# A change to a kernel

A Trainium2 kernel in raw Bass. Each change is traced through the code before it is run; then its result is given, and at the end why.

## The inputs

From the reference program:

~~~python
kernel_name = 'mk_decoder_preln_d1_seqx_r4_af5c03'
~~~

The reference program's inputs, by name, type and shape:

~~~text
x: float32 [8, 256, 512]
ctx_2048: float32 [8, 256, 512]
L0_attn_Wq: float32 [512, 512]
L0_attn_Wkv: float32 [512, 512]
L0_attn_Wo: float32 [512, 512]
L0_attn_bo: float32 [512]
L0_xattn_ssm_kernel: float32 [32, 512]
L0_xattn_D: float32 [32]
L0_ffn_gate_w: float32 [64, 512]
L0_ffn_e_bias: float32 [64]
L0_ffn_w1: float32 [64, 256, 512]
L0_ffn_w2: float32 [64, 512, 256]
L0_ffn_shared_up_w: float32 [1024, 512]
L0_ffn_shared_down_w: float32 [512, 1024]
~~~

## The kernel

This version passes the check below. Parts that the changes do not touch are left out, as marked.

~~~python
import numpy as np
from contextlib import ExitStack
import concourse.bass as bass
from concourse import mybir
P = 128
B, S, D = 8, 256, 512
T = B * S
NT = T // P
DC = D // P
H, KVH, HD = 16, 8, 32
NEG = -1e9
WIN, GLOB = 128, 64
PAIRS = B // 2
QB = 3
SH, SD = 32, 8
NPAIR = 36
E, K, NG, TKG, CAP, I = 64, 6, 8, 4, 128, 256
SHD = 1024
ROWS = T + P
XW = D + E
EPS = 1e-5
TILES3 = list(range(1, NT, 2)) + list(range(0, NT, 2))
NBANK = 8
class Fills:
    def __init__(self, before, names, times=1):
        self.before, self.at, per = list(before), {}, [0] * NBANK
        for name, bank in names:
            assert name not in self.at, name
            self.at[name] = (bank, per[bank])
            per[bank] += 1
        self.per = per
        self.after = [a + times * b for a, b in zip(before, per)]
    def bank(self, name):
        return self.at[name][0]
    def free(self, name, i=0):
        bank, n = self.at[name]
        return (self.before[bank] + n + 1) + i * self.per[bank]
    def drained(self, name, i=0):
        return self.free(name, i) + 1
    def all_drained(self, bank):
        return self.after[bank] + 1
    def filled(self, name, i=0):
        bank, n = self.at[name]
        return (self.before[bank] + n + 1) + i * self.per[bank]
def program(nc, a, out):
    f32, u32 = mybir.dt.float32, mybir.dt.uint32
    ALU, ACT, AX = mybir.AluOpType, mybir.ActivationFunctionType, mybir.AxisListType
    V, G, A, TE = nc.vector, nc.gpsimd, nc.scalar, nc.tensor
    ds = bass.ds
    toep = nc.dram_tensor("toeplitz_rows", (SH, P + D), f32, kind="Internal").ap()
    xrows = nc.dram_tensor("token_rows", (ROWS, XW), f32, kind="Internal").ap()
    ctx = ExitStack()
    with ctx:
        def sb(name, shape, dt=f32):
            return ctx.enter_context(nc.sbuf_tensor(name, shape, dt))
        def sem(name):
            return ctx.enter_context(nc.semaphore(name))
        X = sb("residual", [P, NT, D])
        QT2 = sb("features_T", [P, DC, T])
        x3T = QT2
        ident = sb("ident", [P, P])
# ... lines 62 to 76 left out
        AREA = 34400
        arena = sb("arena", [P, AREA])
        place = [0]
        def carve(shape, at=None, rows=P):
            n = int(np.prod(shape))
            if at is not None:
                place[0] = at
            v = arena[0:rows, place[0]:place[0] + n]
            place[0] += n
            assert place[0] <= AREA, place[0]
            if len(shape) > 1:
                names = "abcde"[:len(shape)]
                v = v.rearrange(f"p ({' '.join(names)}) -> p {' '.join(names)}",
                                **{c: s for c, s in zip(names, shape)})
            return v
        wq = carve([DC, D], at=0)
        wkv = carve([DC, D])
        wo = carve([DC, D])
# ... lines 95 to 105 left out
        vlo = carve([2, D // 2])
        vkey = carve([2, QB, D // 2])
        prob = carve([2, KVH, QB, P])
        pT = carve([KVH, QB, P])
        negmax = carve([2, KVH, QB])
        rowsum = carve([2, KVH, QB])
        rinv = carve([2, KVH, QB])
        inv_s = carve([64])
        asum = carve([4])
        edec = carve([4])
        cgate = carve([3])
        spare = QT2[:].rearrange("p c t -> p (c t)")
        kbd = spare[:, 0:3072].rearrange("p (b c g t) -> p b c g t", b=2, c=2, g=4)
        tq = spare[:, 3072:3072 + 3 * D].rearrange("p (m d) -> p m d", m=3)
        tk = spare[:, 3072 + 3 * D:3072 + 9 * D // 2].rearrange("p (m d) -> p m d", m=3)
        osb = spare[:, 5376:6912].rearrange("p (b q d) -> p b q d", b=2, q=QB)
        oT = carve([2, 4, S])
        NTR = 4
        tring = carve([NTR, D], at=0)
        cring = carve([NTR, DC * B, 12])
        O2 = carve([DC, B, S])
        kvb = carve([NTR, DC * B, NPAIR], at=11904)
# ... lines 128 to 132 left out
        NW = 4
# ... lines 134 to 139 left out
        NX = 4
        x3 = carve([NX, D], at=0)
        W = carve([NT, E], at=9216)
# ... lines 143 to 161 left out
        UE = 8
# ... lines 163 to 169 left out
        ps = ctx.enter_context(nc.psum_tensor("ps", [P, NBANK, 512], f32))
        full = [sem(f"bank{k}_filled") for k in range(NBANK)]
        empt = [sem(f"bank{k}_drained") for k in range(NBANK)]
# ... lines 173 to 184 left out
        asum_ready = sem("asum_ready")
        edec_ready = sem("edec_ready")
        cgate_ready = sem("cgate_ready")
        tq_ready = sem("rope_cos_part_ready")
        rope_ready = sem("rope_ready")
        max_ready = sem("row_max_ready")
        prob_ready = sem("prob_ready")
        stats2_ready = sem("ln2_stats_ready")
        rstd2_ready = sem("ln2_rstd_ready")
        xl2_ready = sem("xl2_ready")
        head_loaded = [sem(f"head_slot{k}_loaded") for k in range(NTR)]
        kv_ready = sem("kv_products_ready")
        qx_ready = sem("q_cyclic_ready")
# ... lines 198 to 226 left out
        turn = [0]
        def rot(*fills):
            for f in fills:
                names.append((f, turn[0] % NBANK))
                turn[0] += 1
        def scores(b, c):
            rot(*[("s", b, c, q) for q in range(QB)])
        def prepared_fills(part):
            rot(*{"xT": [("xT", u) for u in range(4)],
                  "qk": [(f, m) for m in range(3) for f in "qk"],
                  "kqT": [(f, m) for m in range(3) for f in ("kT", "qT")]}[part])
        def pair_fills(more):
# ... lines 239 to 243 left out
            if more:
                prepared_fills("xT")
            rot(*[("pT", 0, 1, q) for q in range(QB)])
            scores(1, 1)
            if more:
                prepared_fills("qk")
            rot(*[("pv", 0, q) for q in range(QB)])
            rot(*[("pT", 1, 0, q) for q in range(QB)])
            rot(*[("pT", 1, 1, q) for q in range(QB)])
            rot(("mean", 0), *[("oT", 0, c) for c in range(2)])
            if more:
                prepared_fills("kqT")
            rot(*[("pv", 1, q) for q in range(QB)])
            rot(("mean", 1), ("wo", 0, 0), *[("oT", 1, c) for c in range(2)])
            rot(("wo", 0, 1), ("wo", 1, 0), ("wo", 1, 1))
        for part in ("xT", "qk", "kqT"):
            prepared_fills(part)
        FA0 = Fills([0] * NBANK, names)
        names = []
        pair_fills(True)
        FA = Fills(FA0.after, names, PAIRS - 1)
        names = []
        pair_fills(False)
        FA1 = Fills(FA.after, names)
        FQ = Fills(FA1.after, [(("x2T", t), 4 + t % 4) for t in range(NT)])
# ... lines 269 to 272 left out
        FC = Fills(FQ.after, names)
# ... lines 274 to 277 left out
        FS = Fills(FC.after, names)
        FE = Fills(FS.after, [(("xgT", s), s % 2) for s in range(UE)] + [(("h", s), 2 + s % 2) for s in range(UE)]
# ... lines 280 to 283 left out
        def _(sp):
# ... lines 285 to 300 left out
            sp.dma_start(toep[:], kpad[:]).then_inc(toep_written, 16)
            sp.wait_ge(full[FA1.bank(("vlo",))], FA1.filled(("vlo",)))
            sp.wait_ge(toep_written, 16)
            toep_v = bass.AP(toep.tensor, 1, [[P + D, SH], [1, P], [1, D]])
# ... lines 305 to 325 left out
        def _(pool):
# ... lines 327 to 333 left out
            G.drain()
            G.affine_select(out=ident[:], in_=ident[:], compare_op=ALU.not_equal, fill=1.0, base=0,
                            pattern=[[-1, P]], channel_multiplier=1).then_inc(consts_ready, 1)
            def ln1_rstd(i):
                pool.wait_ge(stats_ready, i + 1)
                G.tensor_tensor(rstd1[:], rstd1[:], minus_half[:, 0:4], ALU.pow).then_inc(rstd_ready, 1)
            def prepare(F, n, i):
                pool.wait_ge(xln_ready, i * 4 + 4)
                G.tensor_tensor(X[:, ds(i * 4, 4), :], X[:, ds(i * 4, 4), :],
                                bo.unsqueeze(1).broadcast_to((P, 4, D)), ALU.add).then_inc(bo_added, 1)
                for m in range(3):
                    cos = rope[:, min(m, 1), 0, :]
                    for f in "kq":
                        pool.wait_ge(empt[F.bank((f, m))], F.drained((f, m), n))
                    G.tensor_tensor(tk[:, m, :].rearrange("p (h d) -> p h d", d=HD),
                                    ks[:, m, :].rearrange("p (h d) -> p h d", d=HD),
                                    cos.unsqueeze(1).broadcast_to((P, KVH, HD)), ALU.mult)
                    G.tensor_tensor(tq[:, m, :].rearrange("p (h d) -> p h d", d=HD),
                                    qs[:, m, :].rearrange("p (h d) -> p h d", d=HD),
                                    cos.unsqueeze(1).broadcast_to((P, H, HD)), ALU.mult).then_inc(tq_ready, 1)
            ln1_rstd(0)
            pool.wait_ge(tables_loaded, 16 * 4)
            prepare(FA0, 0, 0)
            pool.wait_ge(small_loaded, 32)
            G.tensor_tensor(kpad[:, P:P + 1], kpad[:, P:P + 1], dcol[:], ALU.add).then_inc(pad_ready, 1)
            with pool.Fori(0, PAIRS - 1) as i:
                ln1_rstd(i + 1)
                prepare(FA, i, i + 1)
            def pair_products(s, i):
                pool.wait_ge(head_loaded[s], i * 32 + 32)
                pool.wait_ge(conv_filled[s], i + 1)
                c = cring[:, s, :, :]
                G.tensor_tensor(kvb[:, s, :, 0:32].rearrange("p m (d i) -> p m d i", d=4),
                                c[:, :, 0:SD].unsqueeze(2).broadcast_to((P, DC * B, 4, SD)),
                                bass.AP(c.tensor, c.offset, [list(c.ap[0]), [12, DC * B], [1, 4], [1, SD]]),
                                ALU.mult)
                G.tensor_tensor(kvb[:, s, :, 32:36], c[:, :, 0:4], c[:, :, 4:8], ALU.mult).then_inc(kv_ready, 1)
            def half_sums(s, i):
                pool.wait_ge(conv_used[s], i + 2)
                pv = prodb[:, s % 2, 2 * B:, :, :].rearrange("p m j k -> p (m j) k")
                G.tensor_tensor(halfsum[:, s % 2].rearrange("p m j k -> p (m j) k"), pv[:, :, 0:4], pv[:, :, 4:8],
                                ALU.add).then_inc(half_ready, 1)
# ... lines 376 to 409 left out
            def gather(s):
                pool.indirect_dma_start(xg[:, s, :], None, xrows, bass.IndirectOffsetOnAxis(ap=idxg[:, s:s + 1], axis=0))\
                    .then_inc(xg_loaded[s], 16)
            def scatter(s, i, before):
                pool.wait_ge(y_ready[s % 2], i * (UE // 2) + (s // 2 + 2))
                if before is not None:
                    pool.wait_ge(added, before)
                    pool.sem_inc(scatter_landed, 1)
                pool.indirect_dma_start(out, bass.IndirectOffsetOnAxis(ap=idxs[:, s % 2:s % 2 + 1], axis=0),
                                        ysb[:, s % 2, :], None, compute_op=ALU.add).then_inc(added, 16)
            def scatter_tile(i):
                pool.wait_ge(tile_ready, i + 2)
                pool.wait_ge(added, i * (16 * (UE + 1)) + 16 * UE)
                pool.sem_inc(scatter_landed, 1)
                pool.indirect_dma_start(out, bass.IndirectOffsetOnAxis(ap=idxt[:, 0:1], axis=0),
                                        ytile, None, compute_op=ALU.add).then_inc(added, 16)
# ... lines 426 to 440 left out
        def _(act):
            def load(dst, name, s):
                act.dma_start(dst, a[name]).then_inc(s, 16)
            load(wq, "wq", w_loaded)
            load(wkv, "wkv", w_loaded)
# ... lines 446 to 450 left out
            load(dcol[:], "skip", small_loaded)
            def evacuate(fills, name, i, dst, src, scale=None):
                bank = fills.bank(name)
                act.wait_ge(full[bank], fills.filled(name, i))
                kw = {} if scale is None else {"scale": scale}
                A.activation(dst, src, ACT.Copy, **kw).then_inc(empt[bank], 1)
            def quad(bank, rows=P):
                return ps[0:rows, bank, :].rearrange("p (c t) -> p c t", c=4)
            def exps(b, c, i):
                for q in range(QB):
                    act.wait_ge(max_ready, i * 12 + ((2 * b + c) * QB + q + 1))
                    for k in range(4 * c, 4 * c + 4):
                        ins = A.activation(prob[:, b, k, q, :], prob[:, b, k, q, :], ACT.Exp,
                                           bias=negmax[:, b, k, q:q + 1], scale=1.0,
                                           accum_out=rowsum[:, b, k, q:q + 1])
                    ins.then_inc(prob_ready, 1)
            def probs_T(F, n, b, c):
                for q in (0, 2):
                    name = ("pT", b, c, q)
                    evacuate(F, name, n, pT[:, 4 * c:4 * c + 4, q, :], quad(F.bank(name)))
            def attended_T(F, n, b):
                for c in range(2):
                    name = ("oT", b, c)
                    evacuate(F, name, n,
                             oT[:, b, 2 * c:2 * c + 2, 64:S].rearrange("p r (q t) -> p q r t", q=QB),
                             ps[:, F.bank(name), 0:3 * P].rearrange("p (q r t) -> p q r t", q=QB, r=2))
            def gate_exps(i):
                act.wait_ge(asum_ready, i + 1)
                A.activation(edec, asum, ACT.Exp, scale=-1.0).then_inc(edec_ready, 1)
            def tokens_T(F, n):
                for u in range(4):
                    name = ("xT", u)
                    src = quad(F.bank(name))
                    if u == 2:
                        act.wait_ge(full[F.bank(name)], F.filled(name, n))
                        A.activation(xlnT[:, :, 1, 64:P], src[:, :, 0:64], ACT.Copy)
                        A.activation(xlnT[:, :, 1, 0:64], src[:, :, 64:P], ACT.Copy).then_inc(empt[F.bank(name)], 1)
                    else:
                        evacuate(F, name, n, xlnT[:, :, {0: 0, 1: 2, 3: 3}[u], :], src)
            def lower_v(F, n):
                bank = F.bank(("vlo",))
                act.wait_ge(full[bank], F.filled(("vlo",), n))
                A.activation(vlo, ps[:, bank, :].rearrange("p (b d) -> p b d", b=2), ACT.Copy)
                for b in range(2):
                    rows = slice(64, P) if b == 0 else slice(0, 64)
                    for q in (1, 2):
                        ins = A.activation(vkey[0:64, b, q, :], ps[rows, bank, b * 256:(b + 1) * 256], ACT.Copy)
                ins.then_inc(empt[bank], 1)
            def qk(F, n, i):
                act.wait_ge(cgate_ready, i + 1)
                for m in range(3):
                    evacuate(F, ("q", m), n, qs[:, m, :], ps[:, F.bank(("q", m)), :], scale=cgate[:, m:m + 1])
                    evacuate(F, ("k", m), n, ks[:, m, :], ps[:, F.bank(("k", m)), 0:D // 2])
            def qk_T(F, n):
                bank = F.bank(("kT", 0))
                act.wait_ge(full[bank], F.filled(("kT", 0), n))
                for g in range(4):
                    rows = slice(32 * g, 32 * g + 32)
                    ins = A.activation(kbd[rows, :, :, g, 0:64],
                                       ps[rows, bank, 0:2 * P].rearrange("p (c b t) -> p b c t", c=2, b=2), ACT.Copy)
                ins.then_inc(empt[bank], 1)
                for m in range(3):
                    evacuate(F, ("qT", m), n, qT[:, m, :, :, :].rearrange("p n k t -> p k n t"),
                             quad(F.bank(("qT", m))).rearrange("p k (n t) -> p k n t", n=2))
            def attention(F, n, i, more):
                exps(0, 0, i)
                exps(0, 1, i)
                lower_v(F, n)
                probs_T(F, n, 0, 0)
                if more:
                    tokens_T(F, n)
                probs_T(F, n, 0, 1)
                exps(1, 0, i)
                if more:
                    gate_exps(i + 1)
                exps(1, 1, i)
                if more:
                    qk(F, n, i + 1)
                probs_T(F, n, 1, 0)
                probs_T(F, n, 1, 1)
                attended_T(F, n, 0)
                if more:
                    qk_T(F, n)
                attended_T(F, n, 1)
            tokens_T(FA0, 0)
            gate_exps(0)
            qk(FA0, 0, 0)
            qk_T(FA0, 0)
            with act.Fori(0, PAIRS - 1) as i:
                attention(FA, i, i, True)
# ... lines 541 to 551 left out
            with act.Fori(0, SH // NTR) as i:
                for s in range(NTR):
                    h = i * NTR + s
                    act.wait_ge(conv_used[s], i + 1)
                    A.activation(qx[:, s, :, 0:SD], qv[:, :, ds(h * SD, SD)], ACT.Copy)
                    A.activation(qx[:, s, :, SD:12], qv[:, :, ds(h * SD, 4)], ACT.Copy).then_inc(qx_ready, 1)
            for t in range(0, NT, 2):
                evacuate(FC, ("o", t), 0, oeven[:, t // 2, :], ps[:, FC.bank(("o", t)), :])
# ... lines 560 to 562 left out
            for k in range(2):
                act.wait_ge(full[2 + k], FC.filled(("logit", k)))
                A.activation(t1[:, 8 * k:8 * k + 8, :], ps[:, 2 + k, :].rearrange("p (t e) -> p t e", e=E),
                             ACT.Exp, scale=-1.0).then_inc(empt[2 + k], 1)
            out_v = out[0:T, :].rearrange("(t p) d -> p t d", p=P)
            act.dma_start(out_v[:, NT // 2:, :], X[:, NT // 2:, :]).then_inc(out_written, 16)
            for k in range(NX):
                act.wait_ge(x3_written[k], 16 * (NT // NX))
            for c in range(2):
                for j in range(SHD // P):
# ... lines 573 to 578 left out
            with act.Fori(0, E // UE) as i:
                for s in range(UE):
                    evacuate(FE, ("xgT", s), i, xgT[:, s % 2, :, :], quad(FE.bank(("xgT", s))))
                    if s in (2, 4):
                        k = s // 2 - 1
                        if k == 0:
                            act.wait_ge(empt[7], FE.free(("tile_dn",), i))
                        act.wait_ge(full[6], FE.filled(("tile_up", k), i))
                        A.activation(htile[:, 4 * k:4 * k + 4, :].rearrange("p j t -> p (j t)"), ps[:, 6, :], ACT.Relu).then_inc(empt[6], 1)
                    bank = FE.bank(("h", s))
                    act.wait_ge(full[bank], FE.filled(("h", s), i))
                    act.wait_ge(hsq_ready, i * UE + max(s, 1))
                    A.activation(hrel[:, s % 2, :, :].rearrange("p c t -> p (c t)"), ps[:, bank, 0:2 * P], ACT.Relu)\
                     .then_inc(empt[bank], 1)
        @block.vector
        def _(dve):
            def heads(v):
                return v.rearrange("p (h d) -> p h d", d=HD)
            def scores_out(F, n, b, c):
                for q in range(QB + 1):
                    if q < QB:
                        bank = F.bank(("s", b, c, q))
                        dve.wait_ge(full[bank], F.filled(("s", b, c, q), n))
                        V.scalar_tensor_tensor(prob[:, b, 4 * c:4 * c + 4, q, :],
                                               ps[:, bank, :].rearrange("p (g t) -> p g t", g=4),
                                               1.0 / np.sqrt(HD).astype(np.float32).item(),
                                               bias[:, 4 * c:4 * c + 4, q, :],
                                               op0=ALU.mult, op1=ALU.add).then_inc(empt[bank], 1)
                    if q:
                        dve.wait_ge(empt[F.bank(("s", b, c, q - 1))], F.drained(("s", b, c, q - 1), n))
                        V.tensor_reduce(negmax[:, b, 4 * c:4 * c + 4, q - 1], prob[:, b, 4 * c:4 * c + 4, q - 1, :],
                                        axis=AX.X, op=ALU.max, negate=True).then_inc(max_ready, 1)
            def probs_T(F, n, b, c):
                name = ("pT", b, c, 1)
                bank = F.bank(name)
                dve.wait_ge(full[bank], F.filled(name, n))
                V.tensor_copy(pT[:, 4 * c:4 * c + 4, 1, :], ps[:, bank, :].rearrange("p (g t) -> p g t", g=4))\
                 .then_inc(empt[bank], 1)
            def inverse_sums(b, i):
                dve.wait_ge(prob_ready, i * 12 + (2 * b + 2) * QB)
                V.reciprocal(rinv[:, b, :, :], rowsum[:, b, :, :])
                V.drain()
            def attended(F, n, b):
                for q in range(QB):
                    bank = F.bank(("pv", b, q))
                    dve.wait_ge(full[bank], F.filled(("pv", b, q), n))
                    V.tensor_tensor(heads(osb[:, b, q, :]), heads(ps[:, bank, 0:D // 2]),
                                    rinv[:, b, :, q:q + 1].broadcast_to((P, KVH, HD)), ALU.mult)\
                     .then_inc(empt[bank], 1)
            def mean_rows(F, n, b):
                bank = F.bank(("mean", b))
                dve.wait_ge(full[bank], F.filled(("mean", b), n))
                V.tensor_copy(oT[:, b, :, 0:64].rearrange("p (c r) t -> p c r t", c=2),
                              ps[:, bank, 0:P].rearrange("p (c t) -> p c t", c=2).unsqueeze(2)
                              .broadcast_to((P, 2, 2, 64))).then_inc(empt[bank], 1)
            def project(F, n, b, h, i):
                bank = F.bank(("wo", b, h))
                if b == 0 and h == 0:
                    dve.wait_ge(bo_added, i + 1)
                dve.wait_ge(full[bank], F.filled(("wo", b, h), n))
                xt = X[:, ds(i * 4 + (2 * b + h), 1), :].rearrange("p t d -> p (t d)")
                V.tensor_tensor(xt, xt, ps[:, bank, :], ALU.add).then_inc(empt[bank], 1)
            def ln2_stats(F, n, b, h, i):
                bank = F.bank(("wo", b, h))
                dve.wait_ge(empt[bank], F.drained(("wo", b, h), n))
                V.bn_stats(stats[:, ds(i * 4 + (2 * b + h), 1), :].rearrange("p t d -> p (t d)"),
                           X[:, ds(i * 4 + (2 * b + h), 1), :].rearrange("p t d -> p (t d)"))
            def ln1_stats(i):
                dve.wait_ge(x_loaded, i * 16 + 32)
                for u in range(4):
                    V.bn_stats(stats1[:, u, :], X[:, ds(i * 4 + u, 1), :].rearrange("p t d -> p (t d)"))
                V.drain()
                for u in range(4):
                    V.bn_aggr(meanvar1[:, u, :], stats1[:, u, :])
                V.drain()
                V.tensor_scalar(rstd1[:], meanvar1[:, :, 1], EPS, None, ALU.add).then_inc(stats_ready, 1)
            def ln1(i):
                dve.wait_ge(rstd_ready, i + 1)
                for u in range(4):
                    V.tensor_scalar(xln[:, u, :], X[:, ds(i * 4 + u, 1), :].rearrange("p t d -> p (t d)"),
                                    meanvar1[:, u, 0:1], rstd1[:, u:u + 1], ALU.subtract, ALU.mult)\
                     .then_inc(xln_ready, 1)
            def gate_sums():
                V.drain()
                V.tensor_reduce(asum, xln, axis=AX.X, op=ALU.add, apply_absolute_value=True).then_inc(asum_ready, 1)
            def query_gate(i):
                dve.wait_ge(edec_ready, i + 1)
                V.tensor_scalar(edec, edec, 1.0, None, ALU.add)
                V.drain()
                V.reciprocal(cgate[0:64, 0:1], edec[64:P, 0:1])
                V.reciprocal(cgate[64:P, 0:1], edec[64:P, 2:3])
                V.reciprocal(cgate[:, 1:2], edec[:, 1:2])
                V.reciprocal(cgate[:, 2:3], edec[:, 3:4]).then_inc(cgate_ready, 1)
            def upper_v(F, n):
                bank = F.bank(("vhi",))
                dve.wait_ge(full[bank], F.filled(("vhi",), n))
                v = ps[:, bank, :].rearrange("p (b d) -> p b d", b=2)
                V.tensor_copy(vkey[:, :, 0, :], v)
                V.tensor_copy(vkey[64:P, :, 1, :], v[64:P])
                V.tensor_copy(vkey[64:P, :, 2, :], v[0:64]).then_inc(empt[bank], 1)
            def rotate(F, n, m, i):
                sin = rope[:, min(m, 1), 1, :]
                for f in "kq":
                    dve.wait_ge(empt[F.bank((f, m))], F.drained((f, m), n))
                for src, dst, heads_of in ((ks, kr, KVH), (qs, qr, H)):
                    for lo, hi in ((0, 16), (16, 0)):
                        V.tensor_tensor(heads(dst[:, m, :])[:, :, lo:lo + 16], heads(src[:, m, :])[:, :, hi:hi + 16],
                                        sin[:, lo:lo + 16].unsqueeze(1).broadcast_to((P, heads_of, 16)), ALU.mult)
                V.drain()
                dve.wait_ge(tq_ready, i * 3 + m + 1)
                V.tensor_tensor(kr[:, m, :], kr[:, m, :], tk[:, m, :], ALU.add)
                V.tensor_tensor(qr[:, m, :], qr[:, m, :], tq[:, m, :], ALU.add).then_inc(rope_ready, 1)
            def upper_keys(F, n):
                for b in range(2):
                    name = ("kT", 1 + b)
                    bank = F.bank(name)
                    dve.wait_ge(full[bank], F.filled(name, n))
                    for g in range(4):
                        rows = slice(32 * g, 32 * g + 32)
                        ins = V.tensor_copy(kbd[rows, b, :, g, 64:192],
                                            ps[rows, bank, 0:2 * P].rearrange("p (c t) -> p c t", c=2))
                    ins.then_inc(empt[bank], 1)
            def attention(F, n, i, more):
                scores_out(F, n, 0, 0)
                scores_out(F, n, 0, 1)
                if more:
                    ln1_stats(i + 1)
                upper_v(F, n)
                if more:
                    ln1(i + 1)
                probs_T(F, n, 0, 0)
                scores_out(F, n, 1, 0)
                if more:
                    gate_sums()
                probs_T(F, n, 0, 1)
                scores_out(F, n, 1, 1)
                inverse_sums(0, i)
                if more:
                    query_gate(i + 1)
                    for m in range(3):
                        rotate(F, n, m, i + 1)
                attended(F, n, 0)
                probs_T(F, n, 1, 0)
                probs_T(F, n, 1, 1)
                mean_rows(F, n, 0)
                if more:
                    upper_keys(F, n)
                inverse_sums(1, i)
                attended(F, n, 1)
                mean_rows(F, n, 1)
                tiles = ((0, 0), (0, 1), (1, 0), (1, 1))
                for k in range(4):
                    project(F, n, *tiles[k], i)
                    if k:
                        ln2_stats(F, n, *tiles[k - 1], i)
                ln2_stats(F, n, 1, 1, i)
# ... lines 735 to 751 left out
            for t in range(NT):
                if t >= 4:
                    dve.wait_ge(full[FQ.bank(("x2T", t - 4))], FQ.filled(("x2T", t - 4)))
                V.tensor_scalar(xl2[:, t % 4, :], X[:, t, :], meanvar[:, t, 0:1], rstd[:, t:t + 1],
                                ALU.subtract, ALU.mult).then_inc(xl2_ready, 1)
# ... lines 757 to 773 left out
            def head_sums(s, i):
                dve.wait_ge(conv_used[s], i + 2)
                o = O2.rearrange("p l b s -> p (l b) s")[:, :, ds((i * NTR + s) * SD, SD)]
                V.tensor_reduce(o[:, 0:2 * B, :], prodb[:, s % 2, 0:2 * B], axis=AX.X, op=ALU.add)
                dve.wait_ge(half_ready, i * NTR + s + 1)
                V.tensor_reduce(o[:, 2 * B:, :], halfsum[:, s % 2], axis=AX.X, op=ALU.add).then_inc(conv_done, 1)
# ... lines 780 to 790 left out
            def ln3_stats(t):
                if t % 2:
                    dve.wait_ge(empt[FC.bank(("o", t))], FC.drained(("o", t)))
                else:
                    dve.wait_ge(even_added, t // 2 + 1)
                V.bn_stats(stats[:, t, :], X[:, t, :])
            def ln3_variances(tiles):
                V.drain()
                for t in tiles:
                    V.bn_aggr(meanvar[:, t, :], stats[:, t, :])
                V.drain()
                g = tiles[0]
                V.tensor_scalar(rstd[:].rearrange("p (k g) -> p g k", g=2)[:, g, :],
                                meanvar[:].rearrange("p (k g) s -> p g k s", g=2)[:, g, :, 1], EPS, None,
                                ALU.add).then_inc(stats3_ready, 1)
# ... lines 806 to 934 left out
            def best_keys(dst, src, rounds=range(CAP // 8)):
                for r in rounds:
                    V.max(dst[:, 8 * r:8 * r + 8], src)
                    V.drain()
                    if r < CAP // 8 - 1:
                        V.match_replace(src, dst[:, 8 * r:8 * r + 8], src, 0.0)
                        V.drain()
            def shared_out(c, j):
                bank = FS.bank(("dn", c, j))
                dve.wait_ge(full[bank], FS.filled(("dn", c, j)))
                V.tensor_tensor(X[:, 4 * c + j, :], X[:, 4 * c + j, :], ps[:, bank, :], ALU.add)\
                 .then_inc(empt[bank], 1)
# ... lines 947 to 971 left out
            def hidden_squared(s, i):
                bank = FE.bank(("h", s))
                dve.wait_ge(empt[bank], FE.drained(("h", s), i))
                V.tensor_tensor(hsq[:, s % 2, :, :], hrel[:, s % 2, :, :], hrel[:, s % 2, :, :], ALU.mult)\
                 .then_inc(hsq_ready, 1)
# ... lines 977 to 1004 left out
        def _(pe):
            def fill(fills, name, i=0):
                bank = fills.bank(name)
                pe.wait_ge(empt[bank], fills.free(name, i))
                return bank
            def wait_drained(F, n, names, then):
                latest = {}
                for name in names:
                    bank, turn = F.at[name]
                    if bank not in latest or turn > F.at[latest[bank]][1]:
                        latest[bank] = name
                for bank, name in latest.items():
                    if bank != F.bank(then):
                        pe.wait_ge(empt[bank], F.drained(name, n))
            def product(out_ap, pairs):
                for n, (lhsT, rhs) in enumerate(pairs):
                    ins = TE.matmul(out_ap, lhsT, rhs, start=(n == 0), stop=(n == len(pairs) - 1))
                return ins
            def probs_T(F, n, b, c, i):
                for q in range(QB):
                    pe.wait_ge(prob_ready, i * 12 + ((2 * b + c) * QB + q + 1))
                    bank = fill(F, ("pT", b, c, q), n)
                    for g in range(4):
                        ins = TE.transpose(ps[:, bank, g * P:(g + 1) * P], prob[:, b, 4 * c + g, q, :], ident[:])
                    ins.then_inc(full[bank], 1)
            def scores(F, n, b, c):
                for q in range(QB):
                    bank = fill(F, ("s", b, c, q), n)
                    m, half = (0, b) if q == 0 else (1 + b, q - 1)
                    keys = (kbd[:, b, c, :, 64:192],
                            kbd[:, b, c, :, :].rearrange("p g (n t) -> p g n t", t=64)[:, :, 0:3:2, :],
                            kbd[:, b, c, :, 0:P])[q]
                    TE.matmul(ps[:, bank, :], qT[:, m, half, 2 * c:2 * c + 2, :], keys, start=True, stop=True)\
                        .then_inc(full[bank], 1)
            def attend(F, n, b):
                wait_drained(F, n, [("pT", b, c, q) for c in range(2) for q in range(QB)], ("pv", b, 0))
                for q in range(QB):
                    bank = fill(F, ("pv", b, q), n)
                    for k in range(KVH):
                        ins = TE.matmul(ps[:, bank, k * HD:(k + 1) * HD], pT[:, k, q, :],
                                        vkey[:, b, q, k * HD:(k + 1) * HD], start=True, stop=True)
                    ins.then_inc(full[bank], 1)
            def mean_rows(F, n, b):
                bank = fill(F, ("mean", b), n)
                for c in range(2):
                    ins = product(ps[:, bank, c * 64:(c + 1) * 64],
                                  [(vlo[:, b, c * P:(c + 1) * P], inv_s), (vkey[:, b, 0, c * P:(c + 1) * P], inv_s)])
                ins.then_inc(full[bank], 1)
            def attended_T(F, n, b):
                wait_drained(F, n, [("pv", b, q) for q in range(QB)], ("oT", b, 0))
                for c in range(2):
                    bank = fill(F, ("oT", b, c), n)
                    for q in range(QB):
                        ins = TE.transpose(ps[:, bank, q * P:(q + 1) * P], osb[:, b, q, c * P:(c + 1) * P], ident[:])
                    ins.then_inc(full[bank], 1)
            def project(F, n, b, h):
                if h == 0:
                    wait_drained(F, n, [("mean", b), ("oT", b, 0), ("oT", b, 1)], ("wo", b, 0))
                bank = fill(F, ("wo", b, h), n)
                product(ps[:, bank, :], [(oT[:, b, k, h * P:(h + 1) * P], wo[:, k, :]) for k in range(4)])\
                    .then_inc(full[bank], 1)
            pe.wait_ge(consts_ready, 1)
            tokens = (lambda c: xlnT[:, c, 0:2, :].rearrange("p u t -> p (u t)")[:, 64:64 + P],
                      lambda c: xlnT[:, c, 2, :], lambda c: xlnT[:, c, 3, :])
            def tokens_in(F, n, i):
                for u in range(4):
                    pe.wait_ge(xln_ready, i * 4 + u + 1)
                    bank = fill(F, ("xT", u), n)
                    for c in range(DC):
                        ins = TE.transpose(ps[:, bank, c * P:(c + 1) * P], xln[:, u, c * P:(c + 1) * P], ident[:])
                    ins.then_inc(full[bank], 1)
            def qk(F, n):
                wait_drained(F, n, [("xT", u) for u in range(4)], ("q", 0))
                for m in range(3):
                    for f, w, width in (("q", wq, D), ("k", wkv, D // 2)):
                        bank = fill(F, (f, m), n)
                        product(ps[:, bank, 0:width], [(tokens[m](c), w[:, c, 0:width]) for c in range(DC)])\
                            .then_inc(full[bank], 1)
            def values(F, n):
                for name, rows in (("vhi", tokens[1:]), ("vlo", [lambda c, b=b: xlnT[:, c, b, :] for b in range(2)])):
                    bank = fill(F, (name,), n)
                    for b in range(2):
                        ins = product(ps[:, bank, b * 256:(b + 1) * 256],
                                      [(rows[b](c), wkv[:, c, D // 2:D]) for c in range(DC)])
                    ins.then_inc(full[bank], 1)
            def qk_T(F, n, i):
                for m in range(3):
                    pe.wait_ge(rope_ready, i * 3 + m + 1)
                    bank = fill(F, ("kT", m), n)
                    for c in range(2):
                        ins = TE.transpose(ps[:, bank, c * P:(c + 1) * P], kr[:, m, c * P:(c + 1) * P], ident[:])
                    ins.then_inc(full[bank], 1)
                    bank = fill(F, ("qT", m), n)
                    for k in range(4):
                        ins = TE.transpose(ps[:, bank, k * P:(k + 1) * P], qr[:, m, k * P:(k + 1) * P], ident[:])
                    ins.then_inc(full[bank], 1)
            def qk_T_out(F, n):
                for m in range(3):
                    for f in ("kT", "qT"):
                        pe.wait_ge(empt[F.bank((f, m))], F.drained((f, m), n))
            def attention(F, n, i, more):
                scores(F, n, 0, 0)
                scores(F, n, 0, 1)
                values(F, n)
                probs_T(F, n, 0, 0, i)
                scores(F, n, 1, 0)
                if more:
                    tokens_in(F, n, i + 1)
                probs_T(F, n, 0, 1, i)
                scores(F, n, 1, 1)
                if more:
                    qk(F, n)
                attend(F, n, 0)
                probs_T(F, n, 1, 0, i)
                probs_T(F, n, 1, 1, i)
                mean_rows(F, n, 0)
                attended_T(F, n, 0)
                if more:
                    qk_T(F, n, i + 1)
                attend(F, n, 1)
                mean_rows(F, n, 1)
                project(F, n, 0, 0)
                attended_T(F, n, 1)
                project(F, n, 0, 1)
                project(F, n, 1, 0)
                project(F, n, 1, 1)
                if more:
                    qk_T_out(F, n)
            tokens_in(FA0, 0, 0)
# ... lines 1134 to 1141 left out
            def convolve(s, i):
                pe.wait_ge(head_loaded[s], i * 32 + 32)
                pe.wait_ge(kv_ready, i * NTR + s + 1)
                pe.wait_ge(conv_used[(s + 2) % NTR], i + (s // 2 + 1))
                for lt in range(DC):
                    ins = product(ps[:, 4 * (s % 2) + lt, 0:B * NPAIR],
                                  [(tring[:, s, (lt - mt) * P:(lt - mt + 1) * P],
                                    kvb[:, s, mt * B:(mt + 1) * B, :].rearrange("p b n -> p (b n)"))
                                   for mt in range(lt + 1)])
                ins.then_inc(conv_filled[s], 1)
# ... lines 1152 to 1177 left out
            def logits(t):
                name = ("x3T", t)
                pe.wait_ge(empt[FC.bank(name)], FC.drained(name))
                bank = fill(FC, ("logit", t // 8))
                ins = product(ps[:, bank, (t % 8) * E:(t % 8 + 1) * E],
                              [(x3T[:, c, t * P:(t + 1) * P], gwT[:, c, :]) for c in range(DC)])
                if t in (NT // 2 - 2, NT - 2):
                    ins.then_inc(full[bank], 1)
# ... lines 1186 to 1195 left out
            def shared_up(c, js):
                for j in js:
                    bank = fill(FS, ("up", c, j))
                    product(ps[:, bank, :], [(suT[:, k, j * P:(j + 1) * P], x3T[:, k, c * 512:(c + 1) * 512])
                                             for k in range(DC)]).then_inc(full[bank], 1)
            def shared_down(c, js):
                pe.wait_ge(hid_ready, (c + 1) * (SHD // P))
                for j in js:
                    bank = fill(FS, ("dn", c, j))
                    product(ps[:, bank, :], [(hid[:, c % 2, k, j * P:(j + 1) * P], sdT[:, k, :])
                                             for k in range(SHD // P)]).then_inc(full[bank], 1)
# ... lines 1207 to 1222 left out
            def tokens_T(s, i):
                pe.wait_ge(xg_loaded[s], i * 16 + 16)
                bank = fill(FE, ("xgT", s), i)
                for c in range(DC):
                    ins = TE.transpose(ps[:, bank, c * P:(c + 1) * P], xg[:, s, c * P:(c + 1) * P], ident[:])
                ins.then_inc(full[bank], 1)
            def hidden(s, i):
                pe.wait_ge(empt[FE.bank(("xgT", s))], FE.drained(("xgT", s), i))
                pe.wait_ge(wexp_loaded[s % NW], i * (16 * UE // NW) + (16 * (s // NW) + 16))
                bank = fill(FE, ("h", s), i)
                for j in range(2):
                    ins = product(ps[:, bank, j * P:(j + 1) * P],
                                  [(wring[:, s % NW, c * I + j * P:c * I + (j + 1) * P], xgT[:, s % 2, c, :])
                                   for c in range(DC)])
                ins.then_inc(full[bank], 1)
            def outputs(s, i):
                pe.wait_ge(hsq_ready, i * UE + (s + 2))
                pe.wait_ge(y_ready[s % 2], i * (UE // 2) + (s // 2 + 1))
                product(ps[:, 4 + s % 2, :], [(hsq[:, s % 2, j, :], wring[:, s % NW, DC * I + j * D:DC * I + (j + 1) * D])
                                              for j in range(2)]).then_inc(y_filled[s], 1)
# ... lines 1243 to 1278 left out
def constants():
# ... lines 1280 to 1297 left out
    tri = np.tile((np.arange(8)[None, :] < np.arange(8)[:, None]).astype(f).reshape(1, 64), (P, 1))
    return rope, bias, tri
def kernel(x, ctx_2048, L0_attn_Wq, L0_attn_Wkv, L0_attn_Wo, L0_attn_bo, L0_xattn_ssm_kernel, L0_xattn_D,
# ... lines 1301 to 1303 left out
    C = np.ascontiguousarray
# ... lines 1305 to 1307 left out
    wo = np.asarray(L0_attn_Wo).reshape(2, 4, 2, HD, D).transpose(0, 2, 1, 3, 4).reshape(D, D)
# ... lines 1309 to 1325 left out
    aps = {n: nc.dram_tensor(n, v.shape, mybir.dt.from_np(v.dtype), kind="ExternalInput").ap()
           for n, v in arrays.items()}
    out = nc.dram_tensor("out", (ROWS, D), mybir.dt.float32, kind="ExternalOutput").ap()
# ... lines 1329 to 1332 left out
~~~

## The check

Each version is built for the chip and then run in the instruction-level simulator with its race detector on. The run must end, and the outputs must be finite and agree with the reference within bounds. A version can fail by a data race, a semaphore race, a deadlock, NaN or inf, wrong values, a read of memory that it has not written, or a refusal by the build. The simulator fills memory that was never written with NaN and refuses most reads of bytes that still belong to an earlier tile. The race detector takes semaphore waits and drains, with what follows from them, as order. Queue order serves between TensorE's matmuls and transposes, except in the row-tile case below; on another engine it does not order a compute instruction's write after an earlier compute instruction's read, whatever the distance. It also counts as data races, when nothing orders them, two engines on one PSUM bank and 32-partition quadrant, reads included; two matmuls from different row tiles of one tiling mode into one bank and quadrant; and two Pool instructions in which different Q7 cores both read or both write the same 16 partitions, the cores being counted from each operand's start partition. A wait on an engine's compute instruction covers its earlier compute instructions. Most reads of SBUF or PSUM bytes last written under another tensor's name are refused, padding included.

## Change 1, to the kernel above

~~~diff
--- before.py
+++ after.py
@@ -109,7 +109,6 @@
         pT = carve([KVH, QB, P])
         negmax = carve([2, KVH, QB])
         rowsum = carve([2, KVH, QB])
-        rinv = carve([2, KVH, QB])
         inv_s = carve([64])
         asum = carve([4])
         edec = carve([4])
@@ -118,7 +117,6 @@
         kbd = spare[:, 0:3072].rearrange("p (b c g t) -> p b c g t", b=2, c=2, g=4)
         tq = spare[:, 3072:3072 + 3 * D].rearrange("p (m d) -> p m d", m=3)
         tk = spare[:, 3072 + 3 * D:3072 + 9 * D // 2].rearrange("p (m d) -> p m d", m=3)
-        osb = spare[:, 5376:6912].rearrange("p (b q d) -> p b q d", b=2, q=QB)
         oT = carve([2, 4, S])
         NTR = 4
         tring = carve([NTR, D], at=0)
@@ -188,6 +186,7 @@
         tq_ready = sem("rope_cos_part_ready")
         rope_ready = sem("rope_ready")
         max_ready = sem("row_max_ready")
+        exp_ready = sem("exponentials_ready")
         prob_ready = sem("prob_ready")
         stats2_ready = sem("ln2_stats_ready")
         rstd2_ready = sem("ln2_rstd_ready")
@@ -247,15 +246,14 @@
             scores(1, 1)
             if more:
                 prepared_fills("qk")
-            rot(*[("pv", 0, q) for q in range(QB)])
+            rot(*[("pv", 0, c, q) for c in range(2) for q in range(QB)])
             rot(*[("pT", 1, 0, q) for q in range(QB)])
             rot(*[("pT", 1, 1, q) for q in range(QB)])
-            rot(("mean", 0), *[("oT", 0, c) for c in range(2)])
+            rot(("mean", 0))
             if more:
                 prepared_fills("kqT")
-            rot(*[("pv", 1, q) for q in range(QB)])
-            rot(("mean", 1), ("wo", 0, 0), *[("oT", 1, c) for c in range(2)])
-            rot(("wo", 0, 1), ("wo", 1, 0), ("wo", 1, 1))
+            rot(*[("pv", 1, c, q) for c in range(2) for q in range(QB)])
+            rot(("mean", 1), *[("wo", b, h) for b in range(2) for h in range(2)])
         for part in ("xT", "qk", "kqT"):
             prepared_fills(part)
         FA0 = Fills([0] * NBANK, names)
@@ -337,10 +335,11 @@
             def ln1_rstd(i):
                 pool.wait_ge(stats_ready, i + 1)
                 G.tensor_tensor(rstd1[:], rstd1[:], minus_half[:, 0:4], ALU.pow).then_inc(rstd_ready, 1)
-            def prepare(F, n, i):
+            def add_bias(i):
                 pool.wait_ge(xln_ready, i * 4 + 4)
                 G.tensor_tensor(X[:, ds(i * 4, 4), :], X[:, ds(i * 4, 4), :],
                                 bo.unsqueeze(1).broadcast_to((P, 4, D)), ALU.add).then_inc(bo_added, 1)
+            def rotate(F, n):
                 for m in range(3):
                     cos = rope[:, min(m, 1), 0, :]
                     for f in "kq":
@@ -351,14 +350,31 @@
                     G.tensor_tensor(tq[:, m, :].rearrange("p (h d) -> p h d", d=HD),
                                     qs[:, m, :].rearrange("p (h d) -> p h d", d=HD),
                                     cos.unsqueeze(1).broadcast_to((P, H, HD)), ALU.mult).then_inc(tq_ready, 1)
+            def softmax(b, c, i):
+                for q in range(QB):
+                    pool.wait_ge(exp_ready, i * 12 + ((2 * b + c) * QB + q + 1))
+                    e = prob[:, b, 4 * c:4 * c + 4, q, :]
+                    G.tensor_tensor(e, e, rowsum[:, b, 4 * c:4 * c + 4, q:q + 1].broadcast_to((P, 4, P)), ALU.divide)\
+                     .then_inc(prob_ready, 1)
+            def attention(F, n, i, more):
+                softmax(0, 0, i)
+                softmax(0, 1, i)
+                if more:
+                    ln1_rstd(i + 1)
+                softmax(1, 0, i)
+                softmax(1, 1, i)
+                if more:
+                    rotate(F, n)
+                    add_bias(i + 1)
             ln1_rstd(0)
             pool.wait_ge(tables_loaded, 16 * 4)
-            prepare(FA0, 0, 0)
+            rotate(FA0, 0)
+            add_bias(0)
             pool.wait_ge(small_loaded, 32)
             G.tensor_tensor(kpad[:, P:P + 1], kpad[:, P:P + 1], dcol[:], ALU.add).then_inc(pad_ready, 1)
             with pool.Fori(0, PAIRS - 1) as i:
-                ln1_rstd(i + 1)
-                prepare(FA, i, i + 1)
+                attention(FA, i, i, True)
+            attention(FA1, 0, PAIRS - 1, False)
             def pair_products(s, i):
                 pool.wait_ge(head_loaded[s], i * 32 + 32)
                 pool.wait_ge(conv_filled[s], i + 1)
@@ -463,17 +479,21 @@
                         ins = A.activation(prob[:, b, k, q, :], prob[:, b, k, q, :], ACT.Exp,
                                            bias=negmax[:, b, k, q:q + 1], scale=1.0,
                                            accum_out=rowsum[:, b, k, q:q + 1])
-                    ins.then_inc(prob_ready, 1)
+                    ins.then_inc(exp_ready, 1)
             def probs_T(F, n, b, c):
                 for q in (0, 2):
                     name = ("pT", b, c, q)
                     evacuate(F, name, n, pT[:, 4 * c:4 * c + 4, q, :], quad(F.bank(name)))
-            def attended_T(F, n, b):
-                for c in range(2):
-                    name = ("oT", b, c)
-                    evacuate(F, name, n,
-                             oT[:, b, 2 * c:2 * c + 2, 64:S].rearrange("p r (q t) -> p q r t", q=QB),
-                             ps[:, F.bank(name), 0:3 * P].rearrange("p (q r t) -> p q r t", q=QB, r=2))
+            def attended(F, n, b):
+                for q in range(QB):
+                    name = ("pv", b, 0, q)
+                    bank = F.bank(name)
+                    act.wait_ge(full[bank], F.filled(name, n))
+                    for g in range(4):
+                        rows = slice(32 * g, 32 * g + 32)
+                        ins = A.activation(oT[rows, b, 0:2, 64 * (q + 1):64 * (q + 2)],
+                                           ps[rows, bank, g * P:(g + 1) * P].rearrange("p (r t) -> p r t", r=2), ACT.Copy)
+                    ins.then_inc(empt[bank], 1)
             def gate_exps(i):
                 act.wait_ge(asum_ready, i + 1)
                 A.activation(edec, asum, ACT.Exp, scale=-1.0).then_inc(edec_ready, 1)
@@ -528,10 +548,10 @@
                     qk(F, n, i + 1)
                 probs_T(F, n, 1, 0)
                 probs_T(F, n, 1, 1)
-                attended_T(F, n, 0)
+                attended(F, n, 0)
                 if more:
                     qk_T(F, n)
-                attended_T(F, n, 1)
+                attended(F, n, 1)
             tokens_T(FA0, 0)
             gate_exps(0)
             qk(FA0, 0, 0)
@@ -614,17 +634,16 @@
                 dve.wait_ge(full[bank], F.filled(name, n))
                 V.tensor_copy(pT[:, 4 * c:4 * c + 4, 1, :], ps[:, bank, :].rearrange("p (g t) -> p g t", g=4))\
                  .then_inc(empt[bank], 1)
-            def inverse_sums(b, i):
-                dve.wait_ge(prob_ready, i * 12 + (2 * b + 2) * QB)
-                V.reciprocal(rinv[:, b, :, :], rowsum[:, b, :, :])
-                V.drain()
             def attended(F, n, b):
                 for q in range(QB):
-                    bank = F.bank(("pv", b, q))
-                    dve.wait_ge(full[bank], F.filled(("pv", b, q), n))
-                    V.tensor_tensor(heads(osb[:, b, q, :]), heads(ps[:, bank, 0:D // 2]),
-                                    rinv[:, b, :, q:q + 1].broadcast_to((P, KVH, HD)), ALU.mult)\
-                     .then_inc(empt[bank], 1)
+                    name = ("pv", b, 1, q)
+                    bank = F.bank(name)
+                    dve.wait_ge(full[bank], F.filled(name, n))
+                    for g in range(4):
+                        rows = slice(32 * g, 32 * g + 32)
+                        ins = V.tensor_copy(oT[rows, b, 2:4, 64 * (q + 1):64 * (q + 2)],
+                                            ps[rows, bank, g * P:(g + 1) * P].rearrange("p (r t) -> p r t", r=2))
+                    ins.then_inc(empt[bank], 1)
             def mean_rows(F, n, b):
                 bank = F.bank(("mean", b))
                 dve.wait_ge(full[bank], F.filled(("mean", b), n))
@@ -712,7 +731,6 @@
                     gate_sums()
                 probs_T(F, n, 0, 1)
                 scores_out(F, n, 1, 1)
-                inverse_sums(0, i)
                 if more:
                     query_gate(i + 1)
                     for m in range(3):
@@ -723,7 +741,6 @@
                 mean_rows(F, n, 0)
                 if more:
                     upper_keys(F, n)
-                inverse_sums(1, i)
                 attended(F, n, 1)
                 mean_rows(F, n, 1)
                 tiles = ((0, 0), (0, 1), (1, 0), (1, 1))
@@ -1037,29 +1054,21 @@
                     TE.matmul(ps[:, bank, :], qT[:, m, half, 2 * c:2 * c + 2, :], keys, start=True, stop=True)\
                         .then_inc(full[bank], 1)
             def attend(F, n, b):
-                wait_drained(F, n, [("pT", b, c, q) for c in range(2) for q in range(QB)], ("pv", b, 0))
-                for q in range(QB):
-                    bank = fill(F, ("pv", b, q), n)
-                    for k in range(KVH):
-                        ins = TE.matmul(ps[:, bank, k * HD:(k + 1) * HD], pT[:, k, q, :],
-                                        vkey[:, b, q, k * HD:(k + 1) * HD], start=True, stop=True)
-                    ins.then_inc(full[bank], 1)
+                for c in range(2):
+                    wait_drained(F, n, [("pT", b, c, q) for q in range(QB)], ("pv", b, c, 0))
+                    for q in range(QB):
+                        bank = fill(F, ("pv", b, c, q), n)
+                        TE.matmul(ps[:, bank, :], vkey[:, b, q, c * P:(c + 1) * P], pT[:, 4 * c:4 * c + 4, q, :],
+                                  start=True, stop=True).then_inc(full[bank], 1)
             def mean_rows(F, n, b):
                 bank = fill(F, ("mean", b), n)
                 for c in range(2):
                     ins = product(ps[:, bank, c * 64:(c + 1) * 64],
                                   [(vlo[:, b, c * P:(c + 1) * P], inv_s), (vkey[:, b, 0, c * P:(c + 1) * P], inv_s)])
                 ins.then_inc(full[bank], 1)
-            def attended_T(F, n, b):
-                wait_drained(F, n, [("pv", b, q) for q in range(QB)], ("oT", b, 0))
-                for c in range(2):
-                    bank = fill(F, ("oT", b, c), n)
-                    for q in range(QB):
-                        ins = TE.transpose(ps[:, bank, q * P:(q + 1) * P], osb[:, b, q, c * P:(c + 1) * P], ident[:])
-                    ins.then_inc(full[bank], 1)
             def project(F, n, b, h):
                 if h == 0:
-                    wait_drained(F, n, [("mean", b), ("oT", b, 0), ("oT", b, 1)], ("wo", b, 0))
+                    wait_drained(F, n, [("mean", b)] + [("pv", b, c, q) for c in range(2) for q in range(QB)], ("wo", b, 0))
                 bank = fill(F, ("wo", b, h), n)
                 product(ps[:, bank, :], [(oT[:, b, k, h * P:(h + 1) * P], wo[:, k, :]) for k in range(4)])\
                     .then_inc(full[bank], 1)
@@ -1118,13 +1127,11 @@
                 probs_T(F, n, 1, 0, i)
                 probs_T(F, n, 1, 1, i)
                 mean_rows(F, n, 0)
-                attended_T(F, n, 0)
                 if more:
                     qk_T(F, n, i + 1)
                 attend(F, n, 1)
                 mean_rows(F, n, 1)
                 project(F, n, 0, 0)
-                attended_T(F, n, 1)
                 project(F, n, 0, 1)
                 project(F, n, 1, 0)
                 project(F, n, 1, 1)
~~~

### Trace

1. Hunks in order.
   - The carves `rinv` (48 elements) and the view `osb` go.
   - Semaphore `exp_ready` is added.
   - `pair_fills`: "pv" grows from 3 to 6 fills per b, keyed (b, c, q). The "oT" fills go, and "wo" is regrouped after "mean" 1.
   - Pool: `prepare` splits into `add_bias` and `rotate`. New `softmax` divides `prob` in place by `rowsum` and increments `prob_ready`. New `attention` is used in the loop and once after it.
   - ACT: `exps` increments `exp_ready`. `attended_T` becomes `attended`, which drains ("pv", b, 0, q) into `oT[rows, b, 0:2, ...]`.
   - DVE: `inverse_sums` goes. `attended` drains ("pv", b, 1, q) into `oT[rows, b, 2:4, ...]`.
   - PE: `attend` makes six matmuls per b with `vkey` stationary. `attended_T` goes, and `project` waits on mean and pv.

2. Do the values survive the new product? `TE.matmul(ps[:, bank, :], vkey[:, b, q, c * P:(c + 1) * P], pT[:, 4 * c:4 * c + 4, q, :])` gives 128 output partitions (g, d) and 512 columns (g', r, t), exactly one bank. Only the blocks g = g' are wanted. For g=1, rows 32:64 and columns 128:256 hold head 4c+1 against its own values. The copy puts them at `oT[32:64, b, 2c + r, 64(q+1) + t]`. The old path put osb channel c*128+32g+d at oT index 2c+r, column 64+64q+t, the same place. The three q blocks fill 64:256 and `mean_rows` fills 0:64.

3. Is normalising before the product equal to normalising after? `e / rowsum` is per query row (partition) and head. `prob` has queries on partitions before the transpose, so the (P, 4, 1) slice broadcast over keys is right. The mean rows never used `rinv`. Pool touches SBUF only, and each Q7 core reads and writes its own partitions, since every operand starts at partition 0. The printed code already uses Pool `tensor_tensor` with `pow`. The Trainium skill does not say whether `divide` is accepted there, and no printed line rejects it.

4. Are the softmax handoffs ordered? ACT increments `exp_ready` on the fourth Exp of each (b, c, q), so there are 12 per pair. Pool waits i*12+1..12. Pool increments `prob_ready` 12 times per pair, and PE waits on the same numbers. For pair 0 the first count is 1 and the last 12; for pair 3 they are 37 and 48. Rewriting `rowsum` in pair i+1 follows `max_ready`, which follows a score matmul of pair i+1. PE issues that after its waits on `prob_ready` for pair i, which cover Pool's reads. That suspicion closes on `pe.wait_ge(prob_ready, ...)`.

5. Does Pool's new order starve another queue? DVE's `ln1(i + 1)` needs `rstd_ready`, which Pool gives after softmax (0,0) and (0,1). Those need Exps whose maxima come from `scores_out` (0,0) and (0,1), both before `ln1` on DVE. `ln1_rstd` waits on `stats_ready`, which DVE gives before `upper_v`. No cycle there. `add_bias` now follows `rotate`; `project` waits for `bo_added` at i+1, and that was given one pair earlier.

6. Bank rotation around the enlarged pv group. `rot` gives consecutive fills consecutive banks modulo 8. Part of `pair_fills` before this point is left out, so let pv(0,0,0) have turn p. From the printed lines:
   - p, p+1, p+2: pv(0,0,0..2)
   - p+3, p+4, p+5: pv(0,1,0..2)
   - p+6, p+7, p+8: pT(1,0,0..2)
   - p+9, p+10, p+11: pT(1,1,0..2)
   - p+12: mean 0

   Hence pT(1,0,2) shares a bank with pv(0,0,0), pT(1,1,0) with pv(0,0,1), and pT(1,1,1) with pv(0,0,2). None of this depends on the hidden lines.

7. Who drains pv(0,0,0), and when? Only ACT's `attended(F, n, 0)` does, through `name = ("pv", b, 0, q)` and `ins.then_inc(empt[bank], 1)`. The ACT order in `attention` is `probs_T(F, n, 1, 0)`, `probs_T(F, n, 1, 1)`, then `attended(F, n, 0)`. ACT's `probs_T` handles `for q in (0, 2)`, so it waits for pT(1,0,2) to be filled before it reaches `attended`.

8. Can PE fill pT(1,0,2) first? PE runs `attend(F, n, 0)`, then `probs_T(F, n, 1, 0, i)`. Its `fill` waits `pe.wait_ge(empt[bank], fills.free(name, i))`. If pv(0,0,0) is fill number n of its bank within the pair, pT(1,0,2) is number n+1. Then `free` of pT(1,0,2) is before+n+2 plus the trip term, exactly `drained` of pv(0,0,0). No other fill of that bank lies between, so nothing else can supply the count.

9. Running trip 0. PE fills the six pv banks, of which the first two reuse banks drained by DVE's s(1,1) work and the others banks drained by ACT's `qk`. It transposes pT(1,0,0) at p+6 and pT(1,0,1) at p+7, whose banks last held m = 2 of q and k and are drained by ACT. It then stops at pT(1,0,2), wanting pv(0,0,0) drained. ACT evacuates pT(1,0,0) and waits on `full` for pT(1,0,2). DVE takes pv(0,1,*) and pT(1,0,1), then waits for pT(1,1,1), which PE never reaches. Pool has no increment of `empt` here. The cycle PE → ACT → PE is closed.

10. Was this absent before? Formerly the three pv(0,q) fills were drained by DVE in `attended` ahead of its pT(1,0,1). DVE's wait there was for pv alone, so PE was always released. The new split gives half of the drains to ACT, behind pT waits. The last pair (`more` false) has the same eight-turn distance and the same order. A middle trip is the same but is never reached.

11. The b=1 group, briefly: ACT drains pv(1,0,*) with nothing later ahead of it, and mean 1 and wo follow on DVE. No second cycle shows there. `wait_drained` skips only the bank of `then`, whose `fill` covers it. The oT rewrites in b=0 and b=1 touch separate slices, and the next pair's write follows a PE fill issued after `project`.

12. Weighing. The layout, counts and orders of the softmax data hold up. The pT(1,0,2) fill and ACT's late drain of pv(0,0,0) wait on each other on every schedule, in the first pair. A build refusal of `divide` is the only thing that could come earlier, and nothing printed supports it. The forecast is a deadlock.

Verdict before the run: it deadlocks (chance of passing: 3 in 100).

### Result

The version was refused by the build.

~~~text
AssertionError: tensor_tensor on nc.gpsimd: divide with in0 dt.float32, in1 dt.float32 and out dt.float32 has no Pool-engine datapath: with a floating-point out the Pool engine runs only pow, or add, subtract and mult on floating-point inputs (neuron-cc: NCC_IBIR766 "the Pool engine only supports pow/add/subtract/mult for float TensorTensor", or NCC_IXCG966 / NCC_IXCG083 when in0 is a 32- or 64-bit integer); use nc.vector.tensor_tensor
  line 323, in program: @block.gpsimd
  line 376, in _: attention(FA, i, i, True)
  line 360, in attention: softmax(0, 0, i)
  line 357, in softmax: G.tensor_tensor(e, e, rowsum[:, b, 4 * c:4 * c + 4, q:q + 1].broadcast_to((P, 4, P)), ALU.divide)\
~~~

## Trying a fix

The message names `ALU.divide` in `softmax`, with float32 in `in0`, `in1` and `out`. For floating-point output Pool `tensor_tensor` allows only pow, add, subtract and mult. Change 1 set this off by moving normalisation to Pool; step 3 left its legality open. No other printed Pool instruction divides. A repair must supply 1/rowsum through allowed operations. `minus_half` already serves Pool pow, so rowsum^-0.5, squared, gives it without another handoff; drains must order the dependent instructions.

The refusal also hides the deadlock of steps 7 to 9: PE's fill of pT(1,0,2) wants pv(0,0,0) drained, while ACT waits for that fill before `attended(F, n, 0)`. ACT must drain pv(0,0,*) before `probs_T(F, n, 1, 0)`, which keeps the new split of drains.

~~~diff
--- before.py
+++ after.py
@@ -355,5 +355,10 @@
                     pool.wait_ge(exp_ready, i * 12 + ((2 * b + c) * QB + q + 1))
                     e = prob[:, b, 4 * c:4 * c + 4, q, :]
-                    G.tensor_tensor(e, e, rowsum[:, b, 4 * c:4 * c + 4, q:q + 1].broadcast_to((P, 4, P)), ALU.divide)\
+                    r = rowsum[:, b, 4 * c:4 * c + 4, q]
+                    G.tensor_tensor(r, r, minus_half[:, 0:4], ALU.pow)
+                    G.drain()
+                    G.tensor_tensor(r, r, r, ALU.mult)
+                    G.drain()
+                    G.tensor_tensor(e, e, rowsum[:, b, 4 * c:4 * c + 4, q:q + 1].broadcast_to((P, 4, P)), ALU.mult)\
                      .then_inc(prob_ready, 1)
             def attention(F, n, i, more):
@@ -547,7 +552,7 @@
                 if more:
                     qk(F, n, i + 1)
+                attended(F, n, 0)
                 probs_T(F, n, 1, 0)
                 probs_T(F, n, 1, 1)
-                attended(F, n, 0)
                 if more:
                     qk_T(F, n)
~~~

Pool now runs only pow and mult, and each dependent read follows a drain. ACT's next write of `rowsum` follows `prob_ready` through PE and DVE. With `attended` first, ACT needs only `attend(F, n, 0)`, whose banks are drained by earlier work; pT(1,0,2), pT(1,1,0) and pT(1,1,1) can then be filled. Pow rounding should stay within bounds. The remaining risk is an overlap with left-out carves or a race that the refusal hid; a pass is likely. Chance of passing: 80 in 100.

The patched version passed the check.

The run confirms that the patched version builds and passes, though it was not run on a chip. The patch cures the refusal. The ACT reorder was not run alone, so its need rests on the trace. The try asked for more than that need: ACT must drain pv(0,0,0) before it waits for pT(1,0,2), pv(0,0,1) before it waits for pT(1,1,0), and pv(0,0,2) before it waits for pT(1,1,2), so pT(1,0,0) could still be evacuated first. "Pool now runs only pow and mult" holds for `softmax`; `add_bias`, for one, still adds. The lines that set `minus_half` are left out, so its value of -0.5 was taken from its name and its use in `ln1_rstd`. It gives up the single in-place divide for two small instructions, two drains and a multiply, and overwrites the sums in `rowsum`. ACT also no longer evacuates pT(1,0,0) before draining pv(0,0,*).

## Why change 1 failed

The rule comes from the message: with a floating-point output, a Pool `tensor_tensor` may use only the operations listed there. Before the change VectorE held this work: `V.reciprocal` in `inverse_sums`, then a multiply in `attended`.

The second rule, from the trace: a drain that frees a bank must not stand, in its queue, behind a wait for that bank's next fill, or for any fill that TensorE issues after that one. Formerly VectorE drained every pv(0,q) ahead of its own pT(1,0,1).

On a chip. The build refuses this version, so no program exists and nothing reaches a chip.

The trace in hindsight. Step 3 went wrong. It asked whether `divide` is accepted on Pool and closed on "no printed line rejects it". Step 12 then ranked the build refusal below the deadlock on the same absence. The presence of `pow` was taken as support for another operation, though operations are allowed there by name. The Pool `tensor_tensor` calls printed before the change use only `ALU.add`, `ALU.mult` and `ALU.pow`, while the kernel formed its reciprocal on VectorE; so `divide` had no printed precedent on Pool.

Steps 6 to 10 recount correctly. The deadlock follows from the printed lines but was not run, since the build stopped before it. The patched version does not have it: there `attended(F, n, 0)` stands before `probs_T(F, n, 1, 0)` on ACT.

To carry over. When a change moves float elementwise work to a Pool `tensor_tensor`, check its ALU operation against the ones Pool supports (pow, add, subtract, mult) before tracing semaphores. An operation not shown to be legal there is an open build risk that comes ahead of any run-time deadlock.
